# A change to a kernel

A Trainium2 kernel in raw Bass. Each change is traced through the code before it is run; then its result is given, and at the end why.

## The inputs

From the reference program:

~~~python
kernel_name = 'mk_adaln_ffn_d2_seqx_r8_21e392'
~~~

The reference program's inputs, by name, type and shape:

~~~text
x: float32 [128, 32, 512]
cond_128: float32 [128, 128]
fside_S_0: float32 [32]
L0_cond_weight: float32 [32, 8, 9]
L0_cond_c_weight: float32 [32, 128]
L0_ffn_W_base: float32 [512, 512]
L0_ffn_b_base: float32 [512]
L0_ffn_W_router: float32 [8, 512]
L0_ffn_A: float32 [8, 16, 512]
L0_ffn_B: float32 [8, 512, 16]
L1_cond_W0: float32 [128, 128]
L1_cond_b0: float32 [128]
L1_cond_W1: float32 [128, 128]
L1_cond_b1: float32 [128]
L1_cond_W2: float32 [128, 8]
L1_cond_b2: float32 [8]
L1_cond_weight: float32 [8, 32, 32, 1]
L1_cond_bias_k: float32 [8, 32]
L1_ffn_W_base: float32 [512, 512]
L1_ffn_b_base: float32 [512]
L1_ffn_W_router: float32 [8, 512]
L1_ffn_A: float32 [8, 16, 512]
L1_ffn_B: float32 [8, 512, 16]
~~~

## The kernel

This version passes the check below. Parts that the changes do not touch are left out, as marked.

~~~python
import numpy as np
import concourse.bass as bass
from concourse import mybir
from contextlib import ExitStack
F32 = mybir.dt.float32
F32R = mybir.dt.float32r
U32 = mybir.dt.uint32
ALU = mybir.AluOpType
ACT = mybir.ActivationFunctionType
AX = mybir.AxisListType
P = 128
N, C, D = 128, 32, 512
SPT = P // C
TILES = N // SPT
TAPS, GROUPS = 9, 4
PH = 8
NB = D // PH
NBP = NB + 1
SHIFTS = 2
HALVES = 2
CH = C // HALVES
HP = P // 2
KT = D // P
E, R = 8, 16
# ... lines 25 to 30 stand in the diff
PAIRS = [0, 2, 1, 3]
YH = [4, 1]
YL = [4, 1]
SPLITS = [(HI, HI), (HI, LO), (LO, HI)]
LAST = TILES - 1
LOOP_FROM = 3
# ... lines 37 to 40 left out
IOTA = slice(AR + DH, AR + DH + 2 * E)
EQUAL = slice(IOTA.stop, IOTA.stop + 2 * E)
WEIGHED = slice(EQUAL.stop, EQUAL.stop + 2 * E)
PACK = {"condT": N, "cw": HALVES * P, "W0": P, "W1": P, "W2": E, "side": HALVES, "b0": 1, "b1": 1,
        "b2": E, "ident": P, "iota": E, "own": SPT * E}
def build(nc, d):
    ctx = ExitStack()
    with ctx:
        def sb(name, shape, dt=F32):
            return ctx.enter_context(nc.sbuf_tensor(name, shape, dt))
        def bank(name):
            return ctx.enter_context(nc.psum_tensor(name, [P, 512], F32))
        def sem(name):
            return ctx.enter_context(nc.semaphore(name))
        conv_raw = sb("conv_raw", [P, HALVES, SHIFTS, P])
        conv_w = sb("conv_w", [P, 2, HALVES, SHIFTS, P], F32R)
        wa_raw = [sb(f"wa_raw{y}", [P, KT, AR + DH]) for y in range(2)]
        wb_raw = [sb(f"wb_raw{y}", [P, KT, DH]) for y in range(2)]
        lb_raw = [sb(f"lb_raw{y}", [P, D]) for y in range(2)]
        wa = [sb(f"wa{y}", [P, 2, KT, AR + DH], F32R) for y in range(2)]
        wb = [sb(f"wb{y}", [P, 2, KT, DH], F32R) for y in range(2)]
        lb_w = [sb(f"lb_w{y}", [P, 2, D], F32R) for y in range(2)]
        bias = [sb(f"bias{y}", [P, D]) for y in range(2)]
        pack = sb("pack", [P, sum(PACK.values())])
        at = dict(zip(PACK, np.cumsum([0, *PACK.values()])))
        condT, cw_sb, w0_sb, w1_sb, w2_sb, side_sb, b0_sb, b1_sb, b2_sb, ident, iota, own = (
            pack[:, int(at[k]):int(at[k]) + n] for k, n in PACK.items())
        conv_bias = sb("conv_bias", [P, HALVES, N])
        hid = sb("hid", [P, 2, N])
        att = sb("att", [P, 4, E])
        att_s = sb("att_s", [P, 4])
        att_m = sb("att_m", [P, SPT, E])
        att_mT = sb("att_mT", [SPT * E, N])
        kern_sb = sb("kern_sb", [SPT * E, C * C])
        bk_sb = sb("bk_sb", [SPT * E, P])
        mix_nat = sb("mix_nat", [P, C * C])
        mix = sb("mix", [P, N, C])
        mix_bias = sb("mix_bias", [P, TILES])
        ones = sb("ones", [P, P])
        k_sums = sb("k_sums", [P, 2, AR + D])
        k_sum = sb("k_sum", [P, AR + D])
        column_sums = sb("column_sums", [P, AR + D])
        x_raw = sb("x_raw", [P, HALVES, SPT, NBP])
        x_part = [sb(f"x_part{p}", [P, HALVES, SPT, NBP], F32R) for p in range(2)]
        x_tok = sb("x_tok", [P, D])
        xb = sb("xb", [P, D])
        y0 = sb("y0", [P, HALVES, SPT, NB])
        x1 = sb("x1", [P, D])
        passed = sb("passed", [P, D])
        base_bias = sb("base_bias", [P, D])
        x1b = sb("x1b", [P, D])
        x1_part = [sb(f"x1_part{p}", [P, D], F32R) for p in range(2)]
        mix_part = sb("mix_part", [P, 2, P], F32R)
        cross = sb("cross", [P, KT, P])
        yT = [[sb(f"yT{y}_{p}", [P, KT, P], F32R) for p in range(2)] for y in range(2)]
        res = sb("res", [P, D])
# ... lines 97 to 102 stand in the diff
        hw = [sb(f"hw{y}", [P, ER]) for y in range(2)]
        hwT = [[sb(f"hwT{y}_{p}", [P, P], F32R) for p in range(2)] for y in range(2)]
        ps_conv, ps_t0 = bank("ps_conv"), bank("ps_t0")
        ps_mix = ctx.enter_context(nc.psum_tensor("ps_mix", [P, 2, 512], F32))
        ps_out = [ctx.enter_context(nc.psum_tensor(f"ps_out{y}", [P, 2, 512], F32)) for y in range(2)]
        ps_hwT = [ps_out[0][:, 1, 0:P], ps_t0[:, 0:P]]
        l_wa, l_wb, l_lb, l_bias = ([sem(f"l_{n}{y}") for y in range(2)] for n in ("wa", "wb", "lb", "bias"))
# ... lines 110 to 128 stand in the diff
                return
            eng.wait_ge(semaphore, value)
        def stages(eng, step):
            def at(t):
                step(t, lambda k: 0 <= t + k < TILES)
            for t in range(1, LOOP_FROM):
# ... lines 135 to 140 left out
        def out_banks(y, t):
            return ps_out[0] if isinstance(t, int) and t == LAST else ps_out[y]
        def quarter(part, hi, sample):
            rows, tokens = slice(hi * HP, (hi + 1) * HP), slice(sample * HP, (sample + 1) * HP)
            return (yT[0][part][rows, :, tokens].rearrange("p k (m o) -> p k m o", o=CH),
                    ps_t0[tokens, :].rearrange("p (m l o) -> p l m o", m=SPT, l=PH)[:, hi * KT:(hi + 1) * KT])
        def mixed(part):
            return ps_mix[:, :, :].rearrange("p b (k w t) -> p (b k) w t", w=2, t=P)[:, :, part, :]
        def mixing_half(q):
            return mix_nat[:, q * 512:(q + 1) * 512], (ps_mix[:, 0, :], ps_out[1][:, 1, :])[q]
        block = ctx.enter_context(nc.Block())
        @block.sync
        def _(sp):
            def load_x(t):
                need(sp, s["xh"], t)
                need(sp, s["xl"], t)
                sp.dma_start(x_raw[:, :, :, :], d["x_phase"][t]).then_inc(x_loaded, 16)
            def load_weights(y):
                sp.dma_start(wa_raw[y][:, :, :], d[f"wa{y}"]).then_inc(l_wa[y], 16)
                sp.dma_start(wb_raw[y][:, :, :], d[f"wb{y}"]).then_inc(l_wb[y], 16)
            def load_tok(t):
                need(sp, s["xb"], t)
                sp.dma_start(x_tok[:, :], d["x_tok"][t]).then_inc(tok_loaded, 16)
            sp.dma_start(conv_raw[:, :, :, :], d["conv_w"]).then_inc(l_conv, 16)
# ... lines 165 to 188 stand in the diff
            def step(t, has):
                if has(2):
                    load_x(t + 2)
                if has(-2):
                    store(t - 2)
                load_tok(t + 1)
            stages(sp, step)
# ... lines 196 to 198 left out
            sp.wait_ge(stored, 16 * TILES)
        @block.tensor
        def _(pe):
            mm = nc.tensor.matmul
            def conv(t):
                if isinstance(t, int) and t == 0:
                    pe.wait_ge(conv_w_hi, 1)
                    pe.wait_ge(conv_w_lo, 1)
                need(pe, s["y0"], t)
                pe.wait_ge(s["xh"], t + 1)
                for h in range(HALVES):
                    for n, (dp, wp) in enumerate(SPLITS):
                        if h == 0 and dp == LO:
                            pe.wait_ge(s["xl"], t + 1)
                        for shift in range(SHIFTS):
                            last = mm(ps_conv[:, h * SPT * NB:(h + 1) * SPT * NB], conv_w[:, wp, h, shift, :],
                                      x_part[dp][:, h, :, shift:shift + NB], start=(n == 0 and shift == 0),
                                      stop=(n == len(SPLITS) - 1 and shift == SHIFTS - 1))
                last.then_inc(s["conv"], 1)
            def turn0(t):
                need(pe, s["yl"][0], t * YL[0])
                pe.wait_ge(s["y0"], t + 1)
                for pair in range(SPT // 2):
                    for h in range(HALVES):
# ... lines 223 to 238 stand in the diff
                        pe.wait_ge(s["yl"][y], (t + 1) * YL[y])
                    for k in range(KT):
                        last = mm(out_banks(y, t)[:, 0, 0:AR + DH], yT[y][dp][:, k, :], wa[y][:, wp, k, :],
                                  start=(n == 0 and k == 0), stop=(n == len(SPLITS) - 1 and k == KT - 1),
                                  skip_group_check=True)
# ... lines 244 to 251 stand in the diff
                                  start=(n == 0 and k == 0), stop=False, skip_group_check=True)
                last.then_inc(s["base"][y], 1)
            def turn_hw(y, t):
                pe.wait_ge(s["hw"][y], t + 1)
                mm(ps_hwT[y], hw[y][:, :], ident, is_transpose=True, start=(y == 1), stop=True,
# ... lines 257 to 264 stand in the diff
                        if half == 0 and dp == LO:
                            pe.wait_ge(s["hwl"][y], t + 1)
                        last = mm(out_banks(y, t)[:, half, OUT], hwT[y][dp][:, :],
                                  lb_w[y][:, wp, half * DH:(half + 1) * DH],
                                  start=False, stop=(n == len(SPLITS) - 1), skip_group_check=True)
                last.then_inc(s["b"][y], 1)
            def mix_product(t):
                need(pe, s["yl"][1], t)
# ... lines 273 to 276 left out
                for k in range(KT):
                    b, c = divmod(k * 2 * P, 512)
                    mm(ps_mix[:, b, c:c + 2 * P], x1_part[HI][:, k * P:(k + 1) * P],
                       mix_part[:, :, :].rearrange("p a b -> p (a b)"), start=True, stop=False,
                       skip_group_check=True)
                    last = mm(ps_mix[:, b, c:c + P], x1_part[LO][:, k * P:(k + 1) * P], mix_part[:, HI, :],
                              start=False, stop=True, skip_group_check=True)
                last.then_inc(s["mix"], 1)
            def keep_busy(count):
# ... lines 286 to 292 stand in the diff
                last = mm(ps_mix[:, 0, h * N:(h + 1) * N], cw_sb[:, h * P:(h + 1) * P], condT, start=True, stop=True)
            last.then_inc(cb_mm, 1)
            pe.wait_ge(mlp_act, 1)
            mm(ps_mix[:, 1, N:2 * N], w1_sb, hid[:, 0, :], start=True, stop=True).then_inc(mlp_mm, 1)
            def kernel_scores():
# ... lines 298 to 313 stand in the diff
                if has(-2):
                    turn_hw(1, t - 2)
                second_product(0, t)
                if has(-2):
                    b_product(1, t - 2)
                conv(t + 1)
                first_product(1, t - 1, before_low=lambda: turn_hw(0, t))
# ... lines 321 to 344 stand in the diff
            turn_hw(1, LAST - 2)
            second_product(0, LAST)
            b_product(1, LAST - 2)
            turn_hw(0, LAST)
            b_product(0, LAST)
            first_product(1, LAST - 1)
            mix_product(LAST)
            second_product(1, LAST - 1)
            first_product(1, LAST, before_low=lambda: turn_hw(1, LAST - 1))
            b_product(1, LAST - 1)
            second_product(1, LAST)
            turn_hw(1, LAST)
            b_product(1, LAST)
        @block.scalar
        def _(act):
            def copy(dst, src):
                return nc.scalar.activation(dst, src, ACT.Copy)
            def split_x(t):
# ... lines 363 to 395 stand in the diff
                for hi in range(2):
                    dst, src = quarter(HI, hi, sample)
                    copy(dst, src).then_inc(s["yh"][0], 1)
            def split_x1(t):
                act.wait_ge(s["x1"], t + 1)
                need(act, s["mix"], t)
                copy(x1_part[HI][:, :], x1[:, :]).then_inc(s["x1h"], 1)
            def save_sums():
                act.wait_ge(sums_mm, 1)
                copy(column_sums[:, 0:AR + DH], ps_out[1][:, 0, 0:AR + DH]).then_inc(sums_ready, 1)
                copy(column_sums[:, AR + DH:AR + D], ps_out[1][:, 1, OUT]).then_inc(sums_ready, 1)
            def pass_bias(t):
                if isinstance(t, int) and t == 0:
                    act.wait_ge(sums_ready, 2)
                    act.wait_ge(mixb_ready, 1)
                need(act, s["bb"], t)
                nc.scalar.activation(passed[:, :], column_sums[:, AR:AR + D], ACT.Copy,
                                     scale=mix_bias[:, bass.ds(t, 1)]).then_inc(s["passed"], 1)
            def split_mix(t):
                need(act, s["mix"], t)
                copy(mix_part[:, HI, :], mix[:, bass.ds(t * SPT, SPT), :].rearrange("p a b -> p (a b)")
                     ).then_inc(s["mh"], 1)
            def turned_hw(y, t):
                act.wait_ge(s["hwt"][y], t + 1)
                need(act, s["b"][y], t)
                copy(hwT[y][HI][:, :], ps_hwT[y]).then_inc(s["hwh"][y], 1)
            def save_cross(t):
                act.wait_ge(s["mix"], t + 1)
                need(act, s["y1"], t)
                copy(cross[:, :, :], mixed(1)).then_inc(s["cross"], 1)
            def turned1(t):
                act.wait_ge(s["y1"], t + 1)
                need(act, s["base"][1], t)
                copy(yT[1][HI][:, :, :], mixed(0)).then_inc(s["yh"][1], 1)
            def step(t, has):
                weigh(0, t)
# ... lines 432 to 445 stand in the diff
                turned0(t + 1, 0)
                turned0(t + 1, 1)
# ... lines 448 to 468 stand in the diff
            turned_hw(1, LAST - 2)
            save_cross(LAST - 1)
            turned1(LAST - 1)
            split_mix(LAST)
            turned_hw(0, LAST)
            split_x1(LAST)
            pass_bias(LAST)
            weigh(1, LAST - 1)
            save_cross(LAST)
            turned1(LAST)
            turned_hw(1, LAST - 1)
            weigh(1, LAST)
            turned_hw(1, LAST)
        @block.vector
        def _(dve):
# ... lines 484 to 502 stand in the diff
                conv_w[:, HI, :, :, :].bitcast(F32)).then_inc(conv_w_lo, 1)
            dve.wait_ge(s["xh"], 1)
            low(x_part[LO][:, :, :, :], x_raw[:, :, :, :], x_part[HI][:, :, :, :].bitcast(F32)).then_inc(s["xl"], 1)
            dve.wait_ge(cb_mm, 1)
            dve.wait_ge(l_pack, 16)
            for h in range(HALVES):
                v.tensor_scalar(conv_bias[:, h, :].rearrange("p (t q a) -> p t a q", q=2, a=2),
                                ps_mix[:, 0, h * N:(h + 1) * N].rearrange("p (t a q) -> p t a q", q=2, a=2),
                                side_sb[:, h:h + 1], None, ALU.add).then_inc(cb_ready, 1)
            def scores():
# ... lines 513 to 532 stand in the diff
                return out_banks(y, t)[:, 0, columns].rearrange("p (k e) -> p k e", e=E)
            def done(y, t, n):
                dve.wait_ge(s["route"][y], t * LINKS[y] + n)
            def held():
                v.memset(mark[:, :], 0.0)
            def choose(y, t):
                def link(instruction):
                    instruction.then_inc(s["route"][y], 1)
                out = out_banks(y, t)
                logits = out[:, 0, ER:AR]
                if isinstance(t, int) and t == 0:
                    dve.wait_ge(s["ar"][y], 1)
                    if y == 1:
                        dve.wait_ge(sums_ready, 1)
                    v.tensor_copy(pairs(y, t, IOTA), iota.unsqueeze(1).to_broadcast([P, 2, E])).then_inc(iota_ready[y], 1)
                dve.wait_ge(s["ar"][y], t + 1)
                if y == 1:
                    link(v.scalar_tensor_tensor(out=out[:, 0, 0:AR], in0=column_sums[:, 0:AR],
                                                scalar=mix_bias[:, bass.ds(t, 1)], in1=out[:, 0, 0:AR],
                                                op0=ALU.mult, op1=ALU.add))
                    done(y, t, 1)
                held()
                v.max(top[y][:, :], logits).then_inc(s["top"][y], 1)
                dve.wait_ge(s["top"][y], t + 1)
                held()
                link(v.max_index(top_i[y][:, :], top[y][:, :], logits))
                done(y, t, y + 1)
                link(v.tensor_tensor(pairs(y, t, EQUAL), pairs(y, t, IOTA),
                                     top_i[y][:, 0:2].unsqueeze(2).to_broadcast([P, 2, E]), ALU.is_equal))
            def gate(y, t):
                def link(instruction):
# ... lines 564 to 571 stand in the diff
                v.tensor_tensor(hw[y][:, :].rearrange("p (e r) -> p e r", e=E),
                                out_banks(y, t)[:, 0, 0:ER].rearrange("p (e r) -> p e r", e=E),
                                gates[y][:, :].unsqueeze(2).to_broadcast([P, E, R]),
                                ALU.mult).then_inc(s["hw"][y], 1)
            def turned_hw(y, t):
                dve.wait_ge(s["hwh"][y], t + 1)
                low(hwT[y][LO][:, :], ps_hwT[y], hwT[y][HI][:, :].bitcast(F32)).then_inc(s["hwl"][y], 1)
            def halves(features):
                return features[:, :].rearrange("p (h d) -> p h d", h=2)
            def result(t):
# ... lines 582 to 584 left out
                v.tensor_tensor(halves(res), ps_out[1][:, :, OUT], halves(x1b), ALU.add).then_inc(s["out"], 1)
            def last_result():
                dve.wait_ge(s["b"][1], LAST + 1)
                dve.wait_ge(s["x1b"], LAST + 1)
                v.tensor_tensor(halves(res_last), out_banks(1, LAST)[:, :, OUT], halves(base_bias),
                                ALU.add).then_inc(s["out"], 1)
            def middle(t):
# ... lines 592 to 596 left out
                v.tensor_tensor(halves(x1), ps_out[0][:, :, OUT], halves(xb), ALU.add).then_inc(s["x1"], 1)
            def conv_out(t):
                if isinstance(t, int) and t == 0:
                    dve.wait_ge(cb_ready, HALVES)
                dve.wait_ge(s["conv"], t + 1)
                need(dve, s["t0"], t)
                v.tensor_tensor(y0[:, :, :, :], ps_conv[:, :].rearrange("p (h j b) -> p h j b", h=HALVES, j=SPT),
                                conv_bias[:, :, bass.ds(t * SPT, SPT)].unsqueeze(3)
                                .to_broadcast([P, HALVES, SPT, NB]), ALU.add).then_inc(s["y0"], 1)
            def turned0(t, sample):
                dve.wait_ge(s["yh"][0], t * YH[0] + 2 * sample + 2)
                for hi in range(2):
                    dst, src = quarter(LO, hi, sample)
                    low(dst, src, quarter(HI, hi, sample)[0].bitcast(F32)).then_inc(s["yl"][0], 1)
            def sum_mixed(t):
                dve.wait_ge(s["cross"], t + 1)
                v.tensor_tensor(mixed(0), mixed(0), cross[:, :, :], ALU.add).then_inc(s["y1"], 1)
            def turned1(t):
                dve.wait_ge(s["yh"][1], t + 1)
                low(yT[1][LO][:, :, :], mixed(0), yT[1][HI][:, :, :].bitcast(F32)).then_inc(s["yl"][1], 1)
            def step(t, has):
# ... lines 618 to 624 left out
                turned1(t - 1)
                conv_out(t + 1)
                if isinstance(t, int) and t == 1:
# ... lines 628 to 630 left out
                middle(t)
                turned0(t + 1, 0)
                turned0(t + 1, 1)
                gate(1, t - 1)
                if isinstance(t, int) and t == 1:
# ... lines 636 to 658 stand in the diff
            turned_hw(1, LAST - 2)
            sum_mixed(LAST - 1)
            result(LAST - 2)
            turned_hw(0, LAST)
            middle(LAST)
            turned1(LAST - 1)
            dve.wait_ge(s["x1h"], LAST + 1)
            low(x1_part[LO][:, :], x1[:, :], x1_part[HI][:, :].bitcast(F32)).then_inc(s["x1l"], 1)
# ... lines 667 to 669 left out
            turned1(LAST)
# ... lines 671 to 677 left out
        def _(pool):
            g = nc.gpsimd
            def split_x(t):
                pool.wait_ge(s["xh"], t + 1)
                g.tensor_tensor(x_part[LO][:, :, :, :], x_raw[:, :, :, :], x_part[HI][:, :, :, :].bitcast(F32),
                                ALU.subtract).then_inc(s["xl"], 1)
            def split_mix(t):
                pool.wait_ge(s["mh"], t + 1)
                g.tensor_tensor(mix_part[:, LO, :], mix[:, bass.ds(t * SPT, SPT), :].rearrange("p a b -> p (a b)"),
                                mix_part[:, HI, :].bitcast(F32), ALU.subtract).then_inc(s["ml"], 1)
            def form_xb(t):
                pool.wait_ge(tok_loaded, 16 * (t + 1))
                need(pool, s["x1"], t)
                g.tensor_tensor(xb[:, :], x_tok[:, :], bias[0][:, :], ALU.add).then_inc(s["xb"], 1)
            def split_x1(t):
                pool.wait_ge(s["x1h"], t + 1)
                g.tensor_tensor(x1_part[LO][:, :], x1[:, :], x1_part[HI][:, :].bitcast(F32),
                                ALU.subtract).then_inc(s["x1l"], 1)
            def form_base_bias(t):
                pool.wait_ge(s["passed"], t + 1)
                need(pool, s["x1b"], t)
                g.tensor_tensor(base_bias[:, :], passed[:, :], bias[1][:, :], ALU.add).then_inc(s["bb"], 1)
            def form_x1b(t, dst=x1b):
# ... lines 701 to 704 left out
                g.tensor_tensor(dst[:, :], x1[:, :], base_bias[:, :], ALU.add).then_inc(s["x1b"], 1)
            def step(t, has):
                form_base_bias(t - 1)
                form_xb(t)
                form_x1b(t - 1)
                split_mix(t)
                split_x1(t)
                if has(2):
# ... lines 713 to 719 stand in the diff
            pool.wait_ge(l_wb[1], 16)
            g.tensor_tensor(k_sums[:, :, AR + DH:AR + D], wb_raw[1][:, 0:2, :], wb_raw[1][:, 2:4, :],
# ... lines 722 to 731 stand in the diff
            form_base_bias(LAST - 1)
            form_xb(LAST)
            form_x1b(LAST - 1)
            split_mix(LAST)
            form_base_bias(LAST)
            form_x1b(LAST, dst=base_bias)
def kernel(**inputs):
# ... lines 739 to 744 left out
    xp = np.zeros((TILES, SPT, HALVES, CH, NBP, PH), x.dtype)
    xp.reshape(TILES, SPT, HALVES, CH, NBP * PH)[..., lead:lead + D] = x.reshape(TILES, SPT, HALVES, CH, D)
# ... lines 747 to 749 left out
    cg = C // GROUPS
# ... lines 751 to 759 left out
    kern = np.tile(wk.transpose(0, 2, 1).reshape(E, C * C), (SPT, 1))
    bk = np.zeros((SPT, E, SPT, C), wk.dtype)
    for j in range(SPT):
        bk[j, :, j, :] = i["L1_cond_bias_k"]
    def weights(layer, order):
        wb, a, r, b = (i[f"L{layer}_ffn_{n}"] for n in ("W_base", "A", "W_router", "B"))
        return {
            f"wa{layer}": order(np.concatenate([a.reshape(ER, D).T, r.T, wb.T[:, :DH]], axis=1)),
            f"wb{layer}": order(wb.T[:, DH:]),
            f"lb{layer}": b.transpose(0, 2, 1).reshape(ER, D),
            f"bias{layer}": np.tile(i[f"L{layer}_ffn_b_base"], (P, 1)),
# ... lines 771 to 773 left out
    pack = {
# ... lines 775 to 780 left out
        "ident": np.eye(P, dtype=f),
        "iota": np.tile(np.arange(E, dtype=f), (P, 1)),
        "own": np.repeat(np.tile(np.eye(SPT, dtype=f), (P // SPT, 1)), E, axis=1),
    }
    assert {k: a.shape[1] for k, a in pack.items()} == PACK
    arrays = {
        "x_phase": xp.reshape(TILES, P, HALVES, SPT, NBP),
        "x_tok": x.reshape(TILES, P, D),
        "conv_w": cw.reshape(P, HALVES, SHIFTS, P),
# ... lines 790 to 798 left out
    d["scratch"] = nc.dram_tensor("scratch", (N, C * C), F32, kind="Internal").ap()
# ... lines 800 to 802 left out
~~~

## The check

Each version is built for the chip and then run in the instruction-level simulator with its race detector on. The run must end, and the outputs must be finite and agree with the reference within bounds. A version can fail by a data race, a semaphore race, a deadlock, NaN or inf, wrong values, a read of memory that it has not written, or a refusal by the build. The simulator fills memory that was never written with NaN and refuses most reads of bytes that still belong to an earlier tile.

## Change 1, to the kernel above

~~~diff
--- before.py
+++ after.py
@@ -25,6 +25,8 @@
 ER = E * R
 AR = ER + E
 SCALING = 2.0
+LORA = SCALING / 2
+FIRST_KS, LAST_KS = slice(0, 2), slice(2, 4)
 HI, LO = 0, 1
 DH = D // 2
 OUT = slice(AR, AR + DH)
@@ -97,6 +99,7 @@
         res_last = sb("res_last", [P, D])
         top = [sb(f"top{y}", [P, 8]) for y in range(2)]
         top_i = [sb(f"top_i{y}", [P, 8], U32) for y in range(2)]
+        half_top = [sb(f"half_top{y}", [P, 2]) for y in range(2)]
         wts = [sb(f"wts{y}", [P, 2]) for y in range(2)]
         gates = [sb(f"gates{y}", [P, E]) for y in range(2)]
         mark = sb("mark", [P, 1])
@@ -110,19 +113,20 @@
         l_conv, l_pack, l_kern = sem("l_conv"), sem("l_pack"), sem("l_kern")
         x_loaded, tok_loaded, stored = sem("x_loaded"), sem("tok_loaded"), sem("stored")
         conv_w_hi, conv_w_lo = sem("conv_w_hi"), sem("conv_w_lo")
-        w_hi = [sem("w_hi0"), sem("w_hi1")]
-        w_lo = [sem("w_lo0"), sem("w_lo1")]
+        wa_hi, wa_lo, wb_hi, wb_lo, lb_hi, lb_lo = (
+            [sem(f"{n}{y}") for y in range(2)] for n in ("wa_hi", "wa_lo", "wb_hi", "wb_lo", "lb_hi", "lb_lo"))
         zeros_ready, ones_ready = sem("zeros_ready"), sem("ones_ready")
         cb_mm, cb_ready = sem("cb_mm"), sem("cb_ready")
         mlp_mm, mlp_act, mlp_dve = sem("mlp_mm"), sem("mlp_act"), sem("mlp_dve")
         mixk_mm, mixb_ready, mix_zero = sem("mixk_mm"), sem("mixb_ready"), sem("mix_zero")
         k_summed, sums_mm, sums_ready = sem("k_summed"), sem("sums_mm"), sem("sums_ready")
         mix_nat_ready, mix_stored, mix_loaded = sem("mix_nat_ready"), sem("mix_stored"), sem("mix_loaded")
+        mix_first = sem("mix_first")
         names = ["xh", "xl", "xb", "conv", "y0", "t0", "x1", "x1h", "x1l", "x1b", "mh", "ml",
                  "mix", "cross", "y1", "passed", "bb", "out"]
         s = {n: sem("s_" + n) for n in names}
         iota_ready = [sem("iota_ready0"), sem("iota_ready1")]
-        for n in ["ar", "top", "wts", "hw", "hwt", "hwh", "hwl", "yh", "yl", "base", "b", "route"]:
+        for n in ["ar", "top", "half", "wts", "hw", "hwt", "hwh", "hwl", "yh", "yl", "base", "b", "route"]:
             s[n] = [sem(f"s_{n}{y}") for y in range(2)]
         def need(eng, semaphore, value):
             if isinstance(value, int) and value <= 0:
@@ -165,24 +169,27 @@
             load_x(0)
             sp.dma_start(pack[:, :], d["pack"]).then_inc(l_pack, 16)
             load_weights(0)
+            sp.dma_start(lb_raw[0][:, :], d["lb0"]).then_inc(l_lb[0], 16)
+            load_x(1)
             sp.dma_start(kern_sb[:, :], d["kern"]).then_inc(l_kern, 16)
             sp.dma_start(bk_sb[:, :], d["bk"]).then_inc(l_kern, 16)
-            sp.dma_start(lb_raw[0][:, :], d["lb0"]).then_inc(l_lb[0], 16)
+            load_tok(0)
             sp.dma_start(bias[0][:, :], d["bias0"]).then_inc(l_bias[0], 16)
-            load_tok(0)
-            load_x(1)
             load_weights(1)
+            sp.dma_start(lb_raw[1][:, :], d["lb1"]).then_inc(l_lb[1], 16)
+            sp.dma_start(bias[1][:, :], d["bias1"]).then_inc(l_bias[1], 16)
+            load_x(2)
+            load_tok(1)
+            sp.wait_ge(mix_zero, 1)
             sp.wait_ge(mix_nat_ready, 2)
+            for n in range(SPT):
+                sp.dma_start(mix[n * C:(n + 1) * C, n, :],
+                             mix_nat[n:n + 1, :].rearrange("p (i o) -> p i o", o=C)).then_inc(mix_first, 16)
             sp.dma_start(d["scratch"], mix_nat[:, :]).then_inc(mix_stored, 16)
-            load_x(2)
             sp.wait_ge(mix_stored, 16)
-            sp.wait_ge(mix_zero, 1)
             for j in range(SPT):
-                sp.dma_start(mix[j * C:(j + 1) * C, j::SPT, :],
-                             d["scratch"][j::SPT, :].rearrange("t (i o) -> i t o", o=C)).then_inc(mix_loaded, 16)
-            sp.dma_start(bias[1][:, :], d["bias1"]).then_inc(l_bias[1], 16)
-            load_tok(1)
-            sp.dma_start(lb_raw[1][:, :], d["lb1"]).then_inc(l_lb[1], 16)
+                sp.dma_start(mix[j * C:(j + 1) * C, SPT + j::SPT, :],
+                             d["scratch"][SPT + j::SPT, :].rearrange("t (i o) -> i t o", o=C)).then_inc(mix_loaded, 16)
             def store(t, result=res):
                 sp.wait_ge(s["out"], t + 1)
                 sp.dma_start(d["out"][t], result[:, :]).then_inc(stored, 16)
@@ -223,16 +230,19 @@
                         k = pair * HALVES + h
                         last = nc.tensor.transpose(ps_t0[:, k * P:(k + 1) * P], y0[:, h, 2 * pair:2 * pair + 2, :], ident)
                 last.then_inc(s["t0"], 1)
-            def first_product(y, t, before_low=None):
+            def first_product(y, t, before_low=None, before_cross=None):
                 if isinstance(t, int) and t == 0:
-                    pe.wait_ge(w_hi[y], 1)
-                    pe.wait_ge(w_lo[y], 1)
+                    pe.wait_ge(wa_hi[y], 2)
                     if y == 1:
                         pe.wait_ge(sums_ready, 2)
                 if not (y == 1 and isinstance(t, int) and t == LAST):
                     need(pe, s["x1"] if y == 0 else s["out"], t)
                 pe.wait_ge(s["yh"][y], (t + 1) * YH[y])
                 for n, (dp, wp) in enumerate(SPLITS):
+                    if wp == LO and isinstance(t, int) and t == 0:
+                        if before_cross:
+                            before_cross()
+                        pe.wait_ge(wa_lo[y], 2)
                     if dp == LO:
                         if before_low:
                             before_low()
@@ -244,8 +254,8 @@
                 last.then_inc(s["ar"][y], 1)
             def second_product(y, t):
                 if isinstance(t, int) and t == 0:
-                    pe.wait_ge(w_hi[y], 2)
-                    pe.wait_ge(w_lo[y], 2)
+                    pe.wait_ge(wb_hi[y], 1)
+                    pe.wait_ge(wb_lo[y], 1)
                 for n, (dp, wp) in enumerate(SPLITS):
                     for k in range(KT):
                         last = mm(out_banks(y, t)[:, 1, OUT], yT[y][dp][:, k, :], wb[y][:, wp, k, :],
@@ -257,8 +267,8 @@
                    skip_group_check=True).then_inc(s["hwt"][y], 1)
             def b_product(y, t):
                 if isinstance(t, int) and t == 0:
-                    pe.wait_ge(w_hi[y], 3)
-                    pe.wait_ge(w_lo[y], 3)
+                    pe.wait_ge(lb_hi[y], 1)
+                    pe.wait_ge(lb_lo[y], 1)
                 pe.wait_ge(s["hwh"][y], t + 1)
                 for half in range(2):
                     for n, (dp, wp) in enumerate(SPLITS):
@@ -286,7 +296,8 @@
                 pe.wait_ge(zeros_ready, 1)
                 for _ in range(count):
                     mm(ps_out[0][:, 0, :], x1_part[HI][:, 0:P], x1_part[HI][:, :], start=True, stop=True)
-            keep_busy(10)
+            keep_busy(9)
+            conv(0)
             pe.wait_ge(l_pack, 16)
             mm(ps_mix[:, 1, 0:N], w0_sb, condT, start=True, stop=True).then_inc(mlp_mm, 1)
             for h in range(HALVES):
@@ -298,16 +309,22 @@
                 pe.wait_ge(mlp_act, 2)
                 mm(ps_mix[:, 1, 2 * N:2 * N + E], hid[:, 1, :], w2_sb, start=True, stop=True).then_inc(mlp_mm, 1)
             def turn_probabilities():
-                pe.wait_ge(mlp_dve, 4)
+                pe.wait_ge(mlp_dve, 9)
                 nc.tensor.transpose(ps_mix[0:SPT * E, 1, 0:N], att_m[:, :, :].rearrange("p a b -> p (a b)"),
                                     ident).then_inc(mlp_mm, 1)
             def mixing_setup():
-                pe.wait_ge(mlp_dve, 5)
+                pe.wait_ge(mlp_dve, 10)
                 pe.wait_ge(l_kern, 32)
                 mm(ps_mix[:, 1, N:2 * N], bk_sb[:, :], att_mT[:, :], start=True, stop=True).then_inc(mlp_mm, 1)
                 for q in range(2):
                     mm(mixing_half(q)[1], att_mT[:, :], kern_sb[:, q * 512:(q + 1) * 512],
                        start=True, stop=True).then_inc(mixk_mm, 1)
+            def column_sums_product():
+                pe.wait_ge(ones_ready, 1)
+                pe.wait_ge(k_summed, 3)
+                pe.wait_ge(mix_nat_ready, 2)
+                mm(ps_out[1][:, 0, 0:AR + DH], ones[:, :], k_sum[:, 0:AR + DH], start=True, stop=True)
+                mm(ps_out[1][:, 1, OUT], ones[:, :], k_sum[:, AR + DH:AR + D], start=True, stop=True).then_inc(sums_mm, 1)
             def step(t, has):
                 first_product(0, t)
                 mix_product(t - 1)
@@ -321,24 +338,15 @@
                 turn0(t + 1)
                 b_product(0, t)
                 second_product(1, t - 1)
-            conv(0)
+            turn0(0)
             kernel_scores()
-            turn0(0)
-            keep_busy(4)
-            turn_probabilities()
-            keep_busy(2)
+            first_product(0, 0, before_cross=turn_probabilities, before_low=lambda: conv(1))
             mixing_setup()
-            first_product(0, 0)
-            conv(1)
             second_product(0, 0)
             turn_hw(0, 0)
             turn0(1)
             b_product(0, 0)
-            pe.wait_ge(ones_ready, 1)
-            pe.wait_ge(k_summed, 3)
-            pe.wait_ge(mix_nat_ready, 2)
-            mm(ps_out[1][:, 0, 0:AR + DH], ones[:, :], k_sum[:, 0:AR + DH], start=True, stop=True)
-            mm(ps_out[1][:, 1, OUT], ones[:, :], k_sum[:, AR + DH:AR + D], start=True, stop=True).then_inc(sums_mm, 1)
+            column_sums_product()
             stages(pe, step)
             first_product(0, LAST)
             mix_product(LAST - 1)
@@ -363,33 +371,25 @@
                 act.wait_ge(x_loaded, 16 * (t + 1))
                 need(act, s["conv"], t)
                 copy(x_part[HI][:, :, :, :], x_raw[:, :, :, :]).then_inc(s["xh"], 1)
-            def high_wa(y):
+            def high_wa_part(y, ks):
                 act.wait_ge(l_wa[y], 16)
-                copy(wa[y][:, HI, :, :], wa_raw[y][:, :, :]).then_inc(w_hi[y], 1)
+                copy(wa[y][:, HI, ks, :], wa_raw[y][:, ks, :]).then_inc(wa_hi[y], 1)
             def high_wb(y):
                 act.wait_ge(l_wb[y], 16)
-                copy(wb[y][:, HI, :, :], wb_raw[y][:, :, :]).then_inc(w_hi[y], 1)
+                copy(wb[y][:, HI, :, :], wb_raw[y][:, :, :]).then_inc(wb_hi[y], 1)
             def high_lb(y):
                 act.wait_ge(l_lb[y], 16)
-                nc.scalar.activation(lb_w[y][:, HI, :], lb_raw[y][:, :], ACT.Copy, scale=SCALING).then_inc(w_hi[y], 1)
-            nc.scalar.preload_act_table(ACT.Gelu)
-            act.wait_ge(l_conv, 16)
-            copy(conv_w[:, HI, :, :, :], conv_raw[:, :, :, :]).then_inc(conv_w_hi, 1)
-            split_x(0)
-            act.wait_ge(l_pack, 16)
-            act.wait_ge(mlp_mm, 1)
-            nc.scalar.activation(hid[:, 0, :], ps_mix[:, 1, 0:N], ACT.Gelu, bias=b0_sb).then_inc(mlp_act, 1)
-            act.wait_ge(mlp_mm, 2)
-            nc.scalar.activation(hid[:, 1, :], ps_mix[:, 1, N:2 * N], ACT.Gelu, bias=b1_sb).then_inc(mlp_act, 1)
-            high_wa(0)
-            act.wait_ge(mlp_dve, 2)
-            nc.scalar.activation(att[:, 1, :], att[:, 0, :], ACT.Exp, bias=att_s[:, 0:1],
-                                 accum_out=att_s[:, 1:2]).then_inc(mlp_act, 1)
+                nc.scalar.activation(lb_w[y][:, HI, :], lb_raw[y][:, :], ACT.Copy, scale=LORA).then_inc(lb_hi[y], 1)
+            def probabilities():
+                act.wait_ge(mlp_dve, 3)
+                nc.scalar.activation(att[:, 2, :], att[:, 1, :], ACT.Tanh).then_inc(mlp_act, 1)
             def weigh(y, t):
                 act.wait_ge(s["top"][y], t + 1)
+                nc.scalar.activation(half_top[y][:, :], top[y][:, 0:2], ACT.Copy, scale=0.5).then_inc(s["half"][y], 1)
+                act.wait_ge(s["half"][y], t + 1)
                 for k in range(2):
-                    nc.scalar.activation(wts[y][:, k:k + 1], top[y][:, 1 - k:2 - k], ACT.Sigmoid, scale=-1.0,
-                                         bias=top[y][:, k:k + 1]).then_inc(s["wts"][y], 1)
+                    nc.scalar.activation(wts[y][:, k:k + 1], top[y][:, 1 - k:2 - k], ACT.Tanh, scale=-0.5,
+                                         bias=half_top[y][:, k:k + 1]).then_inc(s["wts"][y], 1)
             def turned0(t, sample):
                 act.wait_ge(s["t0"], t + 1)
                 need(act, s["base"][0], t)
@@ -432,14 +432,10 @@
                 if has(-2):
                     turned_hw(1, t - 2)
                 save_cross(t - 1)
+                turned1(t - 1)
                 if isinstance(t, int) and t == 1:
-                    save_sums()
-                    pass_bias(0)
-                turned1(t - 1)
+                    act.wait_ge(mix_loaded, 16 * SPT)
                 split_mix(t)
-                if isinstance(t, int) and t == 1:
-                    high_wb(1)
-                    high_lb(1)
                 if has(2):
                     split_x(t + 2)
                 turned_hw(0, t)
@@ -448,21 +444,39 @@
                 split_x1(t)
                 weigh(1, t - 1)
                 pass_bias(t)
+            nc.scalar.preload_act_table(ACT.Gelu)
+            act.wait_ge(l_conv, 16)
+            copy(conv_w[:, HI, :, :, :], conv_raw[:, :, :, :]).then_inc(conv_w_hi, 1)
+            split_x(0)
+            act.wait_ge(l_pack, 16)
+            act.wait_ge(mlp_mm, 1)
+            nc.scalar.activation(hid[:, 0, :], ps_mix[:, 1, 0:N], ACT.Gelu, bias=b0_sb).then_inc(mlp_act, 1)
+            high_wa_part(0, FIRST_KS)
+            act.wait_ge(mlp_mm, 2)
+            nc.scalar.activation(hid[:, 1, :], ps_mix[:, 1, N:2 * N], ACT.Gelu, bias=b1_sb).then_inc(mlp_act, 1)
+            high_wa_part(0, LAST_KS)
             turned0(0, 0)
+            probabilities()
             turned0(0, 1)
+            split_x(1)
             high_wb(0)
             high_lb(0)
-            split_x(1)
-            act.wait_ge(mixk_mm, 2)
-            copy(*mixing_half(1)).then_inc(mix_nat_ready, 1)
+            high_wa_part(1, FIRST_KS)
+            high_wa_part(1, LAST_KS)
             weigh(0, 0)
-            high_wa(1)
+            for q in range(2):
+                act.wait_ge(mixk_mm, q + 1)
+                copy(*mixing_half(q)).then_inc(mix_nat_ready, 1)
             turned_hw(0, 0)
+            high_wb(1)
             turned0(1, 0)
             turned0(1, 1)
+            act.wait_ge(mix_first, 16 * SPT)
+            split_mix(0)
             split_x1(0)
-            act.wait_ge(mix_loaded, 16 * SPT)
-            split_mix(0)
+            save_sums()
+            pass_bias(0)
+            high_lb(1)
             split_x(2)
             stages(act, step)
             weigh(0, LAST)
@@ -484,19 +498,17 @@
             v = nc.vector
             def low(dst, src, hi):
                 return v.tensor_tensor(dst, src, hi, ALU.subtract)
-            def low_wa_part(y, ks):
-                dve.wait_ge(w_hi[y], 1)
-                return low(wa[y][:, LO, ks, :], wa_raw[y][:, ks, :], wa[y][:, HI, ks, :].bitcast(F32))
-            def low_wa(y):
-                low_wa_part(y, slice(0, KT)).then_inc(w_lo[y], 1)
+            def low_wa_part(y, ks, n):
+                dve.wait_ge(wa_hi[y], n)
+                low(wa[y][:, LO, ks, :], wa_raw[y][:, ks, :], wa[y][:, HI, ks, :].bitcast(F32)).then_inc(wa_lo[y], 1)
             def low_wb(y):
-                dve.wait_ge(w_hi[y], 2)
-                low(wb[y][:, LO, :, :], wb_raw[y][:, :, :], wb[y][:, HI, :, :].bitcast(F32)).then_inc(w_lo[y], 1)
+                dve.wait_ge(wb_hi[y], 1)
+                low(wb[y][:, LO, :, :], wb_raw[y][:, :, :], wb[y][:, HI, :, :].bitcast(F32)).then_inc(wb_lo[y], 1)
             def low_lb(y):
-                dve.wait_ge(w_hi[y], 3)
-                v.scalar_tensor_tensor(out=lb_w[y][:, LO, :], in0=lb_raw[y][:, :], scalar=SCALING,
+                dve.wait_ge(lb_hi[y], 1)
+                v.scalar_tensor_tensor(out=lb_w[y][:, LO, :], in0=lb_raw[y][:, :], scalar=LORA,
                                        in1=lb_w[y][:, HI, :].bitcast(F32), op0=ALU.mult,
-                                       op1=ALU.subtract).then_inc(w_lo[y], 1)
+                                       op1=ALU.subtract).then_inc(lb_lo[y], 1)
             v.memset(x1_part[HI][:, :].bitcast(F32), 0.0).then_inc(zeros_ready, 1)
             dve.wait_ge(conv_w_hi, 1)
             low(conv_w[:, LO, :, :, :], conv_raw[:, :, :, :],
@@ -513,20 +525,30 @@
                 dve.wait_ge(mlp_mm, 3)
                 v.tensor_tensor(att[:, 0, :], ps_mix[:, 1, 2 * N:2 * N + E], b2_sb, ALU.add).then_inc(mlp_dve, 1)
                 dve.wait_ge(mlp_dve, 1)
-                v.tensor_reduce(att_s[:, 0:1], att[:, 0, :], AX.X, ALU.max, negate=True).then_inc(mlp_dve, 1)
+                v.tensor_reduce(att_s[:, 0:1], att[:, 0, :], AX.X, ALU.max).then_inc(mlp_dve, 1)
+                dve.wait_ge(mlp_dve, 2)
+                v.tensor_scalar(att[:, 1, :], att[:, 0, :], att_s[:, 0:1], 0.5, ALU.subtract,
+                                ALU.mult).then_inc(mlp_dve, 1)
             def probabilities():
                 dve.wait_ge(mlp_act, 3)
+                v.tensor_scalar(att[:, 1, :], att[:, 2, :], -1.0, 1.0, ALU.mult, ALU.add).then_inc(mlp_dve, 1)
+                dve.wait_ge(mlp_dve, 4)
+                v.reciprocal(att[:, 3, :], att[:, 1, :]).then_inc(mlp_dve, 1)
+                dve.wait_ge(mlp_dve, 5)
+                v.tensor_scalar(att[:, 0, :], att[:, 3, :], 2.0, -1.0, ALU.mult, ALU.add).then_inc(mlp_dve, 1)
+                dve.wait_ge(mlp_dve, 6)
+                v.tensor_reduce(att_s[:, 1:2], att[:, 0, :], AX.X, ALU.add).then_inc(mlp_dve, 1)
+                dve.wait_ge(mlp_dve, 7)
                 v.reciprocal(att_s[:, 2:3], att_s[:, 1:2]).then_inc(mlp_dve, 1)
-                dve.wait_ge(mlp_dve, 3)
-                v.scalar_tensor_tensor(out=att_m[:, :, :], in0=att[:, 1:2, :].to_broadcast([P, SPT, E]),
+                dve.wait_ge(mlp_dve, 8)
+                v.scalar_tensor_tensor(out=att_m[:, :, :], in0=att[:, 0:1, :].to_broadcast([P, SPT, E]),
                                        scalar=att_s[:, 2:3], in1=own.rearrange("p (j e) -> p j e", e=E), op0=ALU.mult,
                                        op1=ALU.mult).then_inc(mlp_dve, 1)
             def turned_probabilities():
                 dve.wait_ge(mlp_mm, 4)
                 v.tensor_copy(att_mT[:, :], ps_mix[0:SPT * E, 1, 0:N]).then_inc(mlp_dve, 1)
-            def mixing_setup():
-                dve.wait_ge(mixk_mm, 1)
-                v.tensor_copy(*mixing_half(0)).then_inc(mix_nat_ready, 1)
+            def mixing_biases():
+                dve.wait_ge(mlp_mm, 5)
                 v.tensor_reduce(mix_bias[:, :], ps_mix[:, 1, N:2 * N].rearrange("p (t j) -> p t j", j=SPT),
                                 AX.X, ALU.add).then_inc(mixb_ready, 1)
             def pairs(y, t, columns):
@@ -564,8 +586,8 @@
                     instruction.then_inc(s["route"][y], 1)
                 done(y, t, y + 2)
                 dve.wait_ge(s["wts"][y], (t + 1) * 2)
-                link(v.tensor_tensor(pairs(y, t, WEIGHED), pairs(y, t, EQUAL),
-                                     wts[y][:, :].unsqueeze(2).to_broadcast([P, 2, E]), ALU.mult))
+                link(v.scalar_tensor_tensor(out=pairs(y, t, WEIGHED), in0=wts[y][:, :].unsqueeze(2).to_broadcast([P, 2, E]),
+                                            scalar=1.0, in1=pairs(y, t, EQUAL), op0=ALU.add, op1=ALU.mult))
                 done(y, t, y + 3)
                 link(v.tensor_reduce(gates[y][:, :], pairs(y, t, WEIGHED).rearrange("p k e -> p e k"), AX.X, ALU.add))
                 done(y, t, y + 4)
@@ -636,23 +658,23 @@
                     low_lb(1)
             conv_out(0)
             scores()
-            low_wa_part(0, slice(0, KT // 2))
+            low_wa_part(0, FIRST_KS, 1)
             probabilities()
+            turned0(0, 0)
             turned_probabilities()
-            low_wa_part(0, slice(KT // 2, KT)).then_inc(w_lo[0], 1)
-            mixing_setup()
-            turned0(0, 0)
             turned0(0, 1)
             low_wb(0)
+            conv_out(1)
             choose(0, 0)
             gate(0, 0)
-            conv_out(1)
+            mixing_biases()
             low_lb(0)
             turned_hw(0, 0)
+            low_wa_part(1, FIRST_KS, 1)
+            turned0(1, 0)
             middle(0)
-            turned0(1, 0)
             turned0(1, 1)
-            low_wa(1)
+            low_wa_part(1, LAST_KS, 2)
             stages(dve, step)
             choose(0, LAST)
             gate(0, LAST)
@@ -713,7 +735,12 @@
                     split_x(t + 2)
             g.memset(mix[:, :, :], 0.0).then_inc(mix_zero, 1)
             g.memset(ones[:, :], 1.0).then_inc(ones_ready, 1)
+            pool.wait_ge(wa_hi[0], 2)
+            g.tensor_tensor(wa[0][:, LO, LAST_KS, :], wa_raw[0][:, LAST_KS, :], wa[0][:, HI, LAST_KS, :].bitcast(F32),
+                            ALU.subtract).then_inc(wa_lo[0], 1)
             split_x(1)
+            pool.wait_ge(l_bias[0], 16)
+            form_xb(0)
             pool.wait_ge(l_wa[1], 16)
             g.tensor_tensor(k_sums[:, :, 0:AR + DH], wa_raw[1][:, 0:2, :], wa_raw[1][:, 2:4, :],
                             ALU.add).then_inc(k_summed, 1)
@@ -722,10 +749,8 @@
                             ALU.add).then_inc(k_summed, 1)
             pool.wait_ge(k_summed, 2)
             g.tensor_tensor(k_sum[:, :], k_sums[:, 0, :], k_sums[:, 1, :], ALU.add).then_inc(k_summed, 1)
-            pool.wait_ge(l_bias[0], 16)
-            form_xb(0)
+            split_mix(0)
             split_x1(0)
-            split_mix(0)
             split_x(2)
             pool.wait_ge(l_bias[1], 16)
             stages(pool, step)
~~~

### Trace

1. The hunks, in order.
- Constants `LORA` = 1.0, `FIRST_KS`, `LAST_KS`; new SBUF `half_top` [P,2].
- Semaphores: `w_hi`/`w_lo` become `wa_*`, `wb_*`, `lb_*`; new `mix_first`, `s["half"]`; 13 more in all.
- Sync: loads reordered; four SBUF-to-SBUF DMAs `mix_nat` to `mix` on `mix_first`; scratch reload starts at `SPT + j`.
- Tensor: new waits, `before_cross`, `conv(0)` earlier, `mlp_dve` 9 and 10, `mixing_setup` after `first_product(0, 0)`.
- Scalar: Exp and Sigmoid become Tanh; both `mixing_half` copies here; prologue reordered.
- Vector: softmax chain, `mixing_biases`, gate product, prologue reordered.
- GpSimd: low part of `wa[0]` for `LAST_KS`; `form_xb(0)` and `split_mix(0)` earlier.

2. Is the arithmetic kept? With z = a − max and t = tanh(z/2), `2.0 * 1/(1−t) − 1` = (1+t)/(1−t) = exp(z). As z ≤ 0, 1−t lies in [1, 2], so the reciprocal is finite. For the router, tanh((top_k − top_other)/2) + 1 = 2·sigmoid, and `LORA` = 1.0 replaces 2.0. The product is unchanged.

3. `mlp_dve` counts: `scores` gives 1, 2, 3; `probabilities` 4 to 9; `turned_probabilities` 10. Scalar waits 3, Tensor waits 9 and 10. Each Vector link waits for its predecessor. The rewrite of `att[:, 1, :]` follows `mlp_act` ≥ 3, the Tanh that read it. Counts agree.

4. Weight semaphores. `wa_hi[0]` reaches 1 (`FIRST_KS`) and 2 (`LAST_KS`). `wa_lo[0]` gets one increment from Vector and one from GpSimd; the only wait is for 2, the full count. `wa_lo[1]` gets two from Vector before `stages`. The GpSimd operands are all SBUF and have the form of `split_x`. `low_wb(1)` has no printed call; lines 628 to 630 are left out.

5. `weigh`. At t = 0 `half_top` is written after `top` ≥ 1 and read after `half` ≥ 1. At t = 1 the overwrite follows `top` ≥ 2, which Vector raises after `gate(y, 0)` waited `wts` ≥ 2. Covered.

6. Bank `ps_mix[:, 0]`, Vector read against Tensor write. The Vector prologue reads `ps_mix[:, 0, h*N:(h+1)*N]` into `conv_bias` and raises `cb_ready`; `conv_out(0)` waits `cb_ready` ≥ 2. `mixing_setup` writes that bank after `mlp_dve` ≥ 10, which lies later in the Vector stream. That wait closes it.

7. Bank `ps_mix[:, 1]`, the read in `mixing_biases`. It waits `mlp_mm` ≥ 5 (increments: w0, w1, scores, transpose, bk). Later matmuls of `mixing_setup` go to `ps_mix[:, 0]` and `ps_out[1][:, 1]`; Scalar's copies read those two banks. The next write, `mix_product(0)`, follows `b_product(0, 0)`, which waits `lb_lo[0]`, raised after `mixing_biases` in the Vector stream. No collision.

8. Bank `ps_mix[:, 1]` earlier. `kernel_scores` writes columns 256 to 263 after `mlp_act` ≥ 2. The transpose waits `mlp_dve` 9, the bk matmul 10. The w1 matmul waits `mlp_act` ≥ 1, and the second Gelu waits `mlp_mm` ≥ 2. Each engine change has its wait.

9. `x_loaded`. `load_x(1)` needs `xh` ≥ 1 and `xl` ≥ 1, so load 0 has landed. `load_x(2)` needs both ≥ 2. One DMA in flight at a time. `load_tok(1)` needs `xb` ≥ 1, from `form_xb(0)` after `tok_loaded` ≥ 16 and `l_bias[0]`, both issued earlier on Sync. No shared count is ambiguous.

10. Can the prologues block in a cycle?
- Tensor `conv(0)` needs `conv_w_*`, `xh`, `xl`: none needs Tensor. `turn0(0)` needs `y0` ≥ 1, which needs `cb_mm`, issued before it.
- `kernel_scores` needs the second Gelu; Scalar passes `l_wa[0]`, issued on Sync before the blocking `load_x(1)`.
- `first_product(0, 0)` needs `yh[0]` ≥ 4, so Scalar `turned0(0, 1)`, behind `probabilities`, which needs `mlp_dve` ≥ 3, so `mlp_mm` ≥ 3. Already issued.
- `turn_probabilities` needs 9: Vector passes `low_wa_part` and `mlp_act` ≥ 3. Met.
- `conv(1)` needs `y0` ≥ 1, `xh` ≥ 2 (Scalar `split_x(1)`), `xl` ≥ 2 (GpSimd). Then `yl[0]` ≥ 4: Vector `turned0(0, 1)` stands behind `turned_probabilities`, whose `mlp_mm` ≥ 4 is already raised.
- Scalar `high_wa_part(1, …)` needs `l_wa[1]`, issued after `load_x(1)` and `load_tok(0)`; `weigh(0, 0)` needs `choose(0, 0)`, behind `low_wb(0)` and `conv_out(1)`. `conv_out(1)` needs `conv` ≥ 2 and `t0` ≥ 1. Met.
- `mixing_setup` precedes `turn_hw(0, 0)`, and Scalar's copies precede `turned_hw(0, 0)`.
- `turn0(1)` needs `yl[0]` ≥ 4, `y0` ≥ 2. Vector `turned0(1, 0)` needs `yh[0]` ≥ 6; Scalar gives it after `t0` ≥ 2 and `base[0]` ≥ 1. `middle(0)` follows; its waits are left out, and `b_product(0, 0)` needs only earlier Vector items.
- Sync reaches the `mix_first` DMAs after `load_x(2)` (`xh`, `xl` ≥ 2), `load_tok(1)` and `mix_nat_ready` ≥ 2. Scalar waits on them only later.
- `column_sums_product` needs `k_summed` ≥ 3, which GpSimd raises before `split_mix(0)`. `save_sums` stands after `split_x1(0)`, which needs `middle(0)` only.
No cycle appears.

11. `yT[0][LO]` overwrite. Vector `turned0(1, 0)` follows `yh[0]` ≥ 6, behind `base[0]` ≥ 1, the end of `second_product(0, 0)`. Ordered. `ps_t0` is written by `turn0(1)` after `yl[0]` ≥ 4.

12. The new `mix` DMAs. For n = 0..3 the destination is partitions 32n to 32n+31, token n, 32 columns; the source is partition n, 1024 elements seen as [1, 32, 32]. The scratch route gave `mix[j*C + i, token, o]` = `mix_nat[token, i*C + o]` for token ≡ j mod 4, which matches for tokens 0 to 3. The reload covers tokens 4+j, …, 124+j, 31 each. Both follow `mix_zero`. Later dims of the source stay inside partition n, as the Trainium skill, "DMA: Bandwidth & Descriptors", requires. The shapes differ, [32, 32] against [1, 32, 32]; whether the builder accepts that, the Trainium skill does not say. `split_mix(0)` waits the full 64 on `mix_first`; `split_mix(1)` the full 64 on `mix_loaded`. GpSimd's reads follow `mh`. The reload writes other tokens than `split_mix(0)` reads.

13. `ps_out[1]`. Bank 1 is written by `mixing_setup`, copied by Scalar, rewritten by `column_sums_product` after `mix_nat_ready` ≥ 2, read by `save_sums` after `sums_mm`. `first_product(1, 0)` waits `sums_ready` ≥ 2. `pass_bias(0)` keeps both waits, and `passed` counts 1 at t = 0, 2 at t = 1.

14. `keep_busy(9)` reads `x1_part[HI]`; `split_x1(0)` overwrites it after `x1` ≥ 1, far downstream of Tensor completions. Scalar `split_x(2)` needs `conv` ≥ 2 and `x_loaded` ≥ 48; `load_x(3)` needs `xh`, `xl` ≥ 3.

15. Semaphores number about 82, against the 256 on the core, of which some are reserved. The gate's `scalar_tensor_tensor` has one PSUM input and one SBUF input.

16. Weighing. No certain fault was found. The riskiest new access is the direct `mix_nat`-to-`mix` DMA: `sp.wait_ge(mix_nat_ready, 2)` and `act.wait_ge(mix_first, 16 * SPT)` order it, leaving only the shape mismatch open. The version should pass.

Verdict before the run: it passes the check (chance of passing: 66 in 100).

### Result

The version passed the check. It also gave the right result on a Trainium2 chip.

## Why change 1 passed

A near version failed with a data race:

~~~text
PsumBankConflict: PSUM bank conflict (core 0): Activation READ(ps_out0) and the earlier PE WRITE(ps_out0) both use PSUM bank 5, partitions 0-31, and nothing orders them: the earlier instruction is PE instruction #71 and engine Activation is only synchronized with PE instructions through #59.
Prior Instruction I-283 :  PE Matmult out=[dt.float32@ps_out0_set+648:[[1024, 128], [1, 256]]] in=[dt.float32r@wb0_set+768:[[2048, 128], [1, 256]], dt.float32r@yT0_1_set+384:[[512, 128], [1, 128]]] start_tensor_calc=False stop_tensor_calc=False tile_size=(128, 128) tile_position=(0, 0)  update:S[s_base0]++1
[cut]
~~~

From that version to this one:

~~~diff
--- before.py
+++ after.py
@@ -264,6 +264,5 @@
             def turn_hw(y, t):
                 pe.wait_ge(s["hw"][y], t + 1)
-                mm(ps_hwT[y], hw[y][:, :], ident, is_transpose=True,
-                   start=(y == 1 or (isinstance(t, int) and t == 0)), stop=True,
+                mm(ps_hwT[y], hw[y][:, :], ident, is_transpose=True, start=(y == 1), stop=True,
                    skip_group_check=True).then_inc(s["hwt"][y], 1)
             def b_product(y, t):
@@ -344,6 +343,6 @@
             first_product(0, 0, before_cross=turn_probabilities, before_low=lambda: conv(1))
             mixing_setup()
+            second_product(0, 0)
             turn_hw(0, 0)
-            second_product(0, 0)
             turn0(1)
             b_product(0, 0)
~~~

The tightest place is bank `ps_out[0][:, 1]`. It takes the TensorE writes of `second_product(0, 0)` into `OUT`, and its first columns are `ps_hwT[0] = ps_out[0][:, 1, 0:P]`, which ScalarE reads in `turned_hw(0, 0)` after `act.wait_ge(s["hwt"][y], t + 1)`.

The rule is in the Trainium skill, "PSUM — Partial Sum Buffer": two engines on one bank and quadrant collide even at disjoint columns, and matmuls complete in program order. Here `second_product(0, 0)` stands before `turn_hw(0, 0)`, so the `hwt` increment also covers its matmuls. The next writes there, in `b_product(0, 0)`, wait on `hwh`, and on `hwl` before half 1. The passing kernel had the same order.

The near version swapped the two calls; its other difference, the transpose's `start` flag at t = 0, orders nothing. `hwt` then fired before `second_product` ran. The message shows this: I-283 writes `ps_out0`, reads `wb0` and `yT0_1`, and raises `s_base0`, so it is the last matmul of `second_product`. ScalarE was synchronized through #59 and the write was #71. The gap of 12 equals 3 splits × 4 k. The ScalarE instruction is cut from the message, but in the printed ScalarE stream only the copy in `turned_hw(0, t)` reads `ps_out[0]`, and by the printed Tensor order #59 is the transpose of `turn_hw(0, 0)`. By the skill such an overlap raises `PSUM_COLLISION` on the chip (near version on chip: not run).

The trace in hindsight. The forecast was right, but the trace never checked the bank that carried the risk. No step notes that `ps_hwT[0]` shares `ps_out[0][:, 1]` with `second_product(0, 0)`; steps 6, 7, 8 and 13 covered only `ps_mix` and `ps_out[1]`, and step 16 named the `mix_first` DMA as riskiest. Step 15's count is false: "about 82" recounts to 91 (8 + 6 + 2 + 12 + 2 + 2 + 3 + 3 + 3 + 3 + 1 = 45, plus 18, 2 and 26), still under the 256 on the core, of which some are reserved. Step 1's "13 more in all" is false too: 12 in place of 4, one `mix_first` and two for `s["half"]` make 11 more. Steps 4 and 10 rested on left-out lines for `low_wb(1)` and `middle`. The build and the chip result settle step 12's shape doubt.

To carry over. When a prologue of TensorE calls is reordered, list every PSUM view that aliases one bank under another name, and check that the semaphore a ScalarE or VectorE reader waits on is raised after the last matmul into that bank and quadrant that is not itself ordered after the read, whatever the columns.
